# A change to a kernel

A Trainium2 kernel in raw Bass. Each change is traced through the code before it is run; then its result is given, and at the end why.

## The inputs

The reference program's inputs, by name, type and shape:

~~~text
dense_ctx: float32 [1024, 16]
ids: int32 [1024, 39]
tbl_0: float32 [1250, 16]
tbl_1: float32 [12500, 16]
tbl_2: float32 [125000, 16]
tbl_3: float32 [1000, 16]
tbl_4: float32 [125000, 16]
tbl_5: float32 [1250, 16]
tbl_6: float32 [125000, 16]
tbl_7: float32 [1250, 16]
tbl_8: float32 [125000, 16]
tbl_9: float32 [1000, 16]
tbl_10: float32 [125000, 16]
tbl_11: float32 [1250, 16]
tbl_12: float32 [125000, 16]
tbl_13: float32 [125000, 16]
tbl_14: float32 [1250, 16]
tbl_15: float32 [1250, 16]
tbl_16: float32 [125000, 16]
tbl_17: float32 [1000, 16]
tbl_18: float32 [125000, 16]
tbl_19: float32 [1000, 16]
tbl_20: float32 [12500, 16]
tbl_21: float32 [1000, 16]
tbl_22: float32 [1000, 16]
tbl_23: float32 [125000, 16]
tbl_24: float32 [1250, 16]
tbl_25: float32 [125000, 16]
tbl_26: float32 [125000, 16]
tbl_27: float32 [12500, 16]
tbl_28: float32 [1250, 16]
tbl_29: float32 [1000, 16]
tbl_30: float32 [1250, 16]
tbl_31: float32 [125000, 16]
tbl_32: float32 [125000, 16]
tbl_33: float32 [1250, 16]
tbl_34: float32 [1250, 16]
tbl_35: float32 [1000, 16]
tbl_36: float32 [12500, 16]
tbl_37: float32 [12500, 16]
tbl_38: float32 [1250, 16]
W_top1: float32 [208, 512]
b_top1: float32 [512]
W_top2: float32 [512, 256]
b_top2: float32 [256]
W_top3: float32 [256, 1]
L0_rec_W0: float32 [1521, 128]
L0_rec_W1: float32 [2496, 128]
~~~

## The kernel

This version passes the check below. Parts that the changes do not touch are left out, as marked.

~~~python
from contextlib import ExitStack
import numpy as np
import concourse.bass as bass
from concourse import mybir
ALU = mybir.AluOpType
ACT = mybir.ActivationFunctionType
AX = mybir.AxisListType
F32 = mybir.dt.float32
F32R = mybir.dt.float32r
BF16 = mybir.dt.bfloat16
I32 = mybir.dt.int32
P = 128
BATCH, FIELDS, DIM, MAPS = 1024, 39, 16, 128
NEXT = MAPS // 2
DENSE, TOP1, TOP2 = 16, 512, 256
BLOCKS = BATCH // P
QUARTERS = 4
TILES = BLOCKS * QUARTERS
DT = DIM // QUARTERS
BANK = 512
COLS = DT * P
PAIR = 2
WIDE = PAIR * COLS
PAIRS = FIELDS * (FIELDS + 1) // 2
FULL0 = PAIRS // P
REST = PAIRS - FULL0 * P
REST_AT = (0, 32, 64)
ROWS_R = REST_AT[-1] + REST
CH0 = FULL0 + 1
OWN = FULL0 - 1
PART = DIM - DT
CH1 = -(-FIELDS // 2)
FPAD = 2 * CH1
HALF = CH1 - 1
QUARTER = P // 4
SPREADS = ((QUARTER, NEXT, 0), (0, QUARTER, 1), (P - QUARTER, QUARTER, 1))
LOW_AT = 64
KR = LOW_AT + FPAD
TILE_EVENTS = "FFR0F0F0FVTVHVF"
FIRST_EVENTS = "FFRZFZFZFVTVHVF"
FIRST_TILES = 3
TOWER_AT = {1: (12, "M"), 2: (8, "N")}
AHEAD = {"F": 0, "H": 0, "V": 0, "0": 1, "Z": 1, "R": 1, "T": 2}
LAYER0, LAYER1, WHOLE, TOWER = "0ZR", "FHV", "0ZV", "MNY"
HEAD_EVENTS = [("T", 0), ("R", 0), ("Z", 0), ("Z", 0), ("T", 1), ("Z", 0)] + [("-", None)] * 3
TAIL_EVENTS = [("-", None)] * 6 + [(k, BLOCKS - 1) for k in TOWER]
RING = 4
XRING = 2
XSEL = 2
SLOTS = 2
NSPLIT = 8
NLOW = 4
NSQ = 4
NPROD = 10
FILL_LEAD = 3
MULT_LEAD = 4
ACT_LEAD = 2
ROUND_LEAD = 3
LOW_LEAD = 1
LAG0 = 3
LAG1 = 1
SPREAD_LEAD = 6
STORE_LAG = 3
RELU_LAG = 3
SUM_LAG = RELU_LAG + 3
DIRECT_PARTS, DIRECT_LAST = [(2, 4), (2, 6)], (3, 1)
CUR_PARTS, CUR_LAST = [(3, 3), (3, 5)], (0, 2)
LAY_OUT_AT = 33
GATHER_AT = 37
GATHER_END = 30
def layer_of(kind):
    return "1" if kind in LAYER1 else "0" if kind in LAYER0 else kind
def with_tower(tiles):
    found = []
    for q, events in enumerate(tiles):
        kinds = list(events)
        if q in TOWER_AT:
            at, kind = TOWER_AT[q]
            kinds.insert(at, kind)
        found.append("".join(kinds))
    return found
def block_events():
    return with_tower([TILE_EVENTS] * QUARTERS)
def first_block():
    return with_tower([FIRST_EVENTS] * FIRST_TILES + [TILE_EVENTS] * (QUARTERS - FIRST_TILES))
def plan():
    events, done = [], {}
    def add(kind, at):
        if kind in AHEAD and at >= TILES:
            return
        if kind in TOWER and at < 0:
            kind = "-"
        layer = layer_of(kind)
        if kind in "HR":
            events.append((kind, at, HALF - 1 if kind == "H" else FULL0))
            return
        n = done.get((layer, at), 0)
        done[layer, at] = n + 1
        events.append((kind, at, PAIR * n))
    for kind, tile in HEAD_EVENTS:
# ... lines 101 to 103 left out
        for kind in kinds:
# ... lines 105 to 108 left out
    for kind, b in TAIL_EVENTS:
        add(kind, b)
    return events
def pair_at():
    two = [(f, g) for g in range(FIELDS) for f in range(g)]
    own = [(f, f) for f in range(FIELDS)]
    two = two[:OWN * P] + own + two[OWN * P:]
    found = [[(r, two[c * P + r]) for r in range(P)] for c in range(FULL0)]
    rest = two[FULL0 * P:]
    found.append([(at + r, pair) for at in REST_AT for r, pair in enumerate(rest)])
    return found
def weight_rows():
    a = -np.ones((P, CH0), np.int64)
    b = -np.ones((P, CH0), np.int64)
    for c, rows in enumerate(pair_at()):
        for r, (f, g) in rows:
            a[r, c] = f * FIELDS + g
            if f != g:
                b[r, c] = g * FIELDS + f
    return a, b
def selections():
    sel = np.zeros((KR, CH0, P), np.float32)
    for c, rows in enumerate(pair_at()):
        for r, pair in rows:
            for f in pair:
                sel[f, c, r] = sel[LOW_AT + f, c, r] = 1
    return sel
def own_squares():
    fold = np.zeros((P, CH0, FIELDS), np.float32)
    for c, rows in enumerate(pair_at()):
        for r, (f, g) in rows:
            if c == FULL0 and r >= REST:
                continue
            for x in {f, g}:
                fold[r, c, x] = 2 if f == g else -1
    return fold
def build(nc, ids, tables, sel_in, fold_in, w0a_in, w0b_in, w1_in, dense_in, top1_in, b1_in, top2_in, b2_in,
          top3_in, eye_in, out):
    events = plan()
    n_ev = len(events)
    head = len(HEAD_EVENTS)
    per_block = sum(map(len, block_events()))
    block_at = [head + per_block * b for b in range(BLOCKS)]
    counted = {"fills": "T" + LAYER0 + TOWER, "slots": "T" + LAYER0 + TOWER, "copies": "T", "steps0": LAYER0,
               "splits": LAYER0 + "HV", "whole": WHOLE, "splits0": LAYER0, "splits1": "HV", "steps1": LAYER1,
               "native": "FH", "rounds": "HV", "low_v": "ZRHV", "low_p": "0"}
    upto = {}
    for name, kinds in counted.items():
        n, upto[name] = 0, []
        for kind, _, _ in events:
            n += kind in kinds
            upto[name].append(n)
    a_block = {name: to[block_at[2]] - to[block_at[1]] for name, to in upto.items()}
    assert not (a_block["slots"] % SLOTS or a_block["splits"] % NSPLIT or a_block["steps0"] % NSQ
                or a_block["steps1"] % NPROD or a_block["whole"] % NLOW)
    split_chunks = sorted({c for kind, _, c in events if kind == "V"})
    def through(name, e, i):
        return upto[name][e] + i * a_block[name]
    first, last, split_of = {}, {}, {}
    for e, (kind, tile, c) in enumerate(events):
        layer = layer_of(kind)
        first.setdefault((layer, tile), e)
        last[layer, tile] = e
        if kind in "HV":
            split_of[tile] = e
    def opens(e):
        return first[layer_of(events[e][0]), events[e][1]] == e
    def closes(e):
        return last[layer_of(events[e][0]), events[e][1]] == e
    def prod(e):
        return (upto["steps1"][e] - 1) % NPROD
    def half(e):
        return (upto["splits"][e] - 1) % NSPLIT
    def lo(e):
        return (upto["whole"][e] - 1) % NLOW
    def sq(e):
        return (upto["steps0"][e] - 1) % NSQ
    def slot_of(e):
        return slot[(upto["slots"][e] - 1) % SLOTS]
    def user_before(e, name, back):
        n = upto[name][e] - back
        return None if n < 1 else upto[name].index(n)
    with ExitStack() as ctx:
        def sb(name, shape, dt=F32):
            return ctx.enter_context(nc.sbuf_tensor(name, shape, dt))
        def sem(name):
            return ctx.enter_context(nc.semaphore(name))
        ids_now = sb("ids_now", [P, FIELDS], I32)
        ids_all = sb("ids_all", [P, BLOCKS, FIELDS], I32)
        rows = sb("rows", [P, FIELDS * DIM])
        rows_kept = sb("rows_kept", [P, DIM, FPAD])
        xrows = sb("xrows", [FPAD, XRING, COLS])
        xsel = sb("xsel", [KR, XSEL, COLS], F32R)
        maps = sb("maps", [P, 2, DIM + 1, P])
        squares = sb("squares", [P, NSQ, WIDE])
        products = sb("products", [P, NPROD, WIDE])
        zh = sb("zh", [P, NSPLIT, WIDE], F32R)
        zl = sb("zl", [P, NLOW, WIDE], F32R)
        w0h = sb("w0h", [P, CH0, MAPS], F32R)
        w0l = sb("w0l", [P, CH0, MAPS], F32R)
        w1 = sb("w1", [P, CH1, MAPS])
        w1x = sb("w1x", [P, 2, MAPS], F32R)
# ... lines 211 to 222 left out
        top3 = sb("top3", [P, TOP2 // P])
        b1 = sb("b1", [P, TOP1 // P])
        b2 = sb("b2", [P, TOP2 // P])
        y_row = sb("y_row", [1, P + BATCH])
        x_dram = nc.dram_tensor("x_dram", (RING, 2, CH1, COLS), F32, kind="Internal").ap()
        stage_sel = maps[:].rearrange("p a d b -> p (a d b)")[0:KR, 0:CH0 * P]
        stage_w0a = squares[:].rearrange("p a c -> p (a c)")[:, 0:CH0 * MAPS]
        stage_w0b = products[:, 0, 0:CH0 * MAPS]
        stage_own = stage_w0a[0:FIELDS, OWN * MAPS:(OWN + 1) * MAPS]
        psum = ctx.enter_context(nc.psum_tensor("psum", [P, 8, BANK], F32))
        slot = [psum[:, PAIR * s:PAIR * s + PAIR, :] for s in range(SLOTS)]
        acc = [psum[:, 4 + s, :] for s in range(2)]
        hid = psum[:, 6:8, :]
# ... lines 236 to 241 left out
        gathered = sem("gathered")
# ... lines 243 to 247 left out
        folded = sem("folded")
        w_ready = sem("w_ready")
        sel_ready = sem("sel_ready")
        filled = sem("filled")
        copied = sem("copied")
        x_split = sem("x_split")
        squared = sem("squared")
        multiplied = sem("multiplied")
        rounded = sem("rounded")
        low_v = sem("low_v")
        low_p = sem("low_p")
        split0_done = sem("split0_done")
        split1_done = sem("split1_done")
# ... lines 261 to 274 left out
        def timeline(engine, slots_of):
            for e in range(-max(FILL_LEAD, SPREAD_LEAD), block_at[loop_from]):
                slots_of(e, 0)
            with engine.Fori(0, loop_to - loop_from) as i:
                for e in range(block_at[loop_from], block_at[loop_from + 1]):
                    slots_of(e, i)
            for e in range(block_at[loop_to], n_ev + SUM_LAG):
                slots_of(e, 0)
        def wait_low(engine, e, i):
            if events[e][0] == "0":
                engine.wait_ge(low_p, through("low_p", e, i))
            else:
                engine.wait_ge(low_v, through("low_v", e, i))
        def wait_split(engine, e, i):
            if events[e][0] in LAYER0:
                engine.wait_ge(split0_done, through("splits0", e, i))
            else:
                engine.wait_ge(split1_done, through("splits1", e, i))
        def wait_read(engine, e, i):
            if events[e][0] == "F":
                engine.wait_ge(native_done, through("native", e, i))
            elif events[e][0] == "V":
                wait_low(engine, e, i)
            else:
                wait_split(engine, e, i)
        def wait_halves(engine, e, i):
            was = user_before(e, "splits", NSPLIT)
            if was is not None:
                wait_split(engine, was, i)
        def kind_of(e):
            return events[e][0] if 0 <= e < n_ev else None
        def tile_slot(e):
            if e < head:
                return -1, -1, -1
            b, at = min((e - head) // per_block, BLOCKS), e - head
            at -= b * per_block
            for q, kinds in enumerate(block_events()):
                if at < len(kinds):
                    return b, q, at
                at -= len(kinds)
            return b, QUARTERS, at
        def dims_of(which, tile):
            q = tile % QUARTERS
            at = q * DT + (q == QUARTERS - 1)
            return maps[:, which, at:at + DT, :].rearrange("p d b -> p (d b)")
        def place_of(e):
            return (e - head) // per_block, (e - head) % per_block
        @block.sync
        def _(sp):
# ... lines 324 to 336 left out
            def store_x(e, i):
                tile = events[e][1]
                sp.wait_ge(copied, through("copies", e, i))
                sp.dma_start(x_dram[tile % RING].rearrange("h n c -> (h n) c"),
                             xrows[:, tile % XRING, :]).then_inc(x_stored[tile % RING], 16)
            def load_dense(b, i):
                src = dense_in[b] if isinstance(i, int) else dense_in[bass.ds(b + i, 1)].rearrange("a d n -> (a d) n")
                sp.dma_start(feat_d[0:DENSE, :], src).then_inc(dense_loaded, 16)
            def slots_of(e, i):
                if kind_of(e - STORE_LAG) == "T":
                    store_x(e - STORE_LAG, i)
                if kind_of(e + SPREAD_LEAD) in tuple(LAYER1):
                    spread_x(e + SPREAD_LEAD, i)
                if kind_of(e - 1) == "M" and events[e - 1][1] + 1 < BLOCKS:
                    sp.wait_ge(filled, through("fills", e - 1, i))
                    load_dense(events[e - 1][1] + 1, i)
            sp.dma_start(ids_now[:], ids[0]).then_inc(ids_loaded, 16)
            sp.dma_start(stage_w0a, w0a_in).then_inc(w0_loaded, 16)
            sp.dma_start(stage_w0b, w0b_in).then_inc(w0_loaded, 16)
            sp.dma_start(fold[:], fold_in).then_inc(w0_loaded, 16)
            sp.dma_start(stage_sel, sel_in).then_inc(sel_loaded, 16)
            sp.dma_start(eye[:], eye_in).then_inc(sel_loaded, 16)
            sp.dma_start(w1[:].rearrange("p c m -> p (c m)"), w1_in).then_inc(w1_loaded, 16)
            sp.dma_start(ids_all[:], ids.rearrange("b p f -> p b f")).then_inc(all_loaded, 16)
            sp.dma_start(top1[:], top1_in).then_inc(top_loaded, 16)
# ... lines 362 to 370 left out
            sp.wait_ge(stored, 16)
        @block.gpsimd
        def _(pool):
            def gather(f):
                pool.indirect_dma_start(rows[:, f * DIM:(f + 1) * DIM], None, tables[f],
                                        bass.IndirectOffsetOnAxis(ap=ids_now[:, f:f + 1], axis=0)).then_inc(gathered, 16)
            def low0(e, i):
                was = user_before(e, "whole", NLOW)
                if was is not None:
                    wait_split(pool, was, i)
                pool.wait_ge(squared, through("steps0", e, i))
                pool.tensor_tensor(zl[:, lo(e), :], squares[:, sq(e), :], zh[:, half(e), :].bitcast(F32),
                                   ALU.subtract).then_inc(low_p, 1)
            def free_slots(b, lo, hi):
                return [at for at in range(lo, hi) if kind_of(block_at[b] + at + LOW_LEAD) != "0"]
            def gathers_at(b, at):
                late = free_slots(1, GATHER_AT, per_block)
                early = free_slots(min(b, 1), 0, GATHER_END)
                before = 0 if b == 0 else len(late)
                if at in late and b + 2 < BLOCKS:
                    n, of = late.index(at), len(late) + len(free_slots(1, 0, GATHER_END))
                elif at in early and b + 1 < BLOCKS:
                    n, of = before + early.index(at), before + len(early)
                else:
                    return ()
                return range(FIELDS * n // of, FIELDS * (n + 1) // of)
            def slots_of(e, i):
                b, at = place_of(e)
                if e >= head and at == GATHER_AT and b + 2 < BLOCKS:
                    pool.wait_ge(laid_out, b + 2 + i)
                if kind_of(e + LOW_LEAD) == "0":
                    low0(e + LOW_LEAD, i)
                if e < head or b >= BLOCKS:
                    return
                for f in gathers_at(b, at):
                    gather(f)
            pool.wait_ge(ids_loaded, 16)
            for f in range(FIELDS):
                gather(f)
            pool.wait_ge(laid_out, 1)
            timeline(pool, slots_of)
        @block.vector
        def _(dve):
            rows_df = rows[:].rearrange("p (f d) -> p d f", d=DIM)
            def lay_out(b, i):
                dve.wait_ge(gathered, 16 * FIELDS * (b + 1) + i * (16 * FIELDS))
                if b > 0:
                    dve.wait_ge(filled, through("fills", first["T", QUARTERS * b - 1], i))
                if b + 1 < BLOCKS:
                    at = (b + 1) * FIELDS + i * FIELDS
                    flat = ids_all[:].rearrange("p b f -> p (b f)")
                    dve.tensor_copy(ids_now[:], flat[:, at:at + FIELDS] if isinstance(i, int) else
                                    flat[:, bass.ds(at, FIELDS)])
                dve.tensor_copy(rows_kept[:, :, FIELDS:FPAD], rows_df[:, :, HALF:HALF + 1])
                dve.tensor_copy(rows_kept[:, :, 0:FIELDS], rows_df).then_inc(laid_out, 1)
            def split_x(e, i):
                tile = events[e][1]
                dve.wait_ge(copied, through("copies", e, i))
                dve.tensor_tensor(xsel[LOW_AT:KR, tile % XSEL, :], slot_of(e)[0:FPAD, 0, :],
                                  xsel[0:FPAD, tile % XSEL, :].bitcast(F32), ALU.subtract).then_inc(x_split, 1)
            def multiply(e, i):
                _, tile, _ = events[e]
                if opens(e):
                    dve.wait_ge(hid_ready, tile + 1 + i * QUARTERS)
                uses = sum(k in LAYER1 and prod(x) == prod(e) for x, (k, _, _) in enumerate(events[:e + 1]))
                dve.wait_ge(spread[prod(e)], 48 * uses + i * (48 * a_block["steps1"] // NPROD))
                to = products[:, prod(e), :].rearrange("p (a b) -> p a b", a=PAIR)
                dve.tensor_tensor(to, to, hid[:, tile % 2:tile % 2 + 1, :].to_broadcast([P, PAIR, COLS]),
                                  ALU.mult).then_inc(multiplied, 1)
            def low0(e, i):
                was = user_before(e, "whole", NLOW)
                if was is not None:
                    wait_split(dve, was, i)
                dve.wait_ge(squared, through("steps0", e, i))
                dve.tensor_tensor(zl[:, lo(e), :], squares[:, sq(e), :], zh[:, half(e), :].bitcast(F32),
                                  ALU.subtract).then_inc(low_v, 1)
            def low_rest(e, i):
                dve.wait_ge(squared, through("steps0", e, i))
                to = zh[REST_AT[2]:ROWS_R, half(e), 0:COLS]
                dve.tensor_tensor(to, squares[REST_AT[2]:ROWS_R, sq(e), 0:COLS], to.bitcast(F32),
                                  ALU.subtract).then_inc(low_v, 1)
            def low1(e, i):
                was = user_before(e, "whole", NLOW)
                if was is not None:
                    wait_split(dve, was, i)
                dve.wait_ge(rounded, through("rounds", e, i))
                dve.tensor_tensor(zl[:, lo(e), :], products[:, prod(e), :], zh[:, half(e), :].bitcast(F32),
                                  ALU.subtract).then_inc(low_v, 1)
            def low_last(e, i):
                dve.wait_ge(rounded, through("rounds", e, i))
                to = zh[NEXT:P, half(e), 0:COLS]
                dve.tensor_tensor(to, products[NEXT:P, prod(e), COLS:WIDE], to.bitcast(F32),
                                  ALU.subtract).then_inc(low_v, 1)
            def sum_part(which, lo, n, b, i, ready, part):
                dve.wait_ge(ready, QUARTERS * b + QUARTERS - 1 + i * QUARTERS)
                dims = maps[lo:P, which, :, n * NEXT:n * NEXT + NEXT]
                dve.tensor_reduce(dims[:, PART, :], dims[:, 0:PART, :].rearrange("p d b -> p b d"), AX.X,
                                  ALU.add).then_inc(part, 1)
            def sum_last(which, feat, lo, b, i, ready, part, feats):
                dve.wait_ge(ready, QUARTERS * (b + 1) + i * QUARTERS)
                dve.wait_ge(part, 2 * (b + 1) + i * 2)
                if b > 0:
                    dve.wait_ge(filled, through("fills", first["M", b - 1], i))
                dve.tensor_reduce(feat[lo:P, :], maps[lo:P, which, PART:].rearrange("p d b -> p b d"), AX.X,
                                  ALU.add).then_inc(feats, 1)
            def slots_of(e, i):
                b, at = place_of(e)
                if kind_of(e + LOW_LEAD) == "Z":
                    low0(e + LOW_LEAD, i)
                if kind_of(e + LOW_LEAD) == "R":
                    low_rest(e + LOW_LEAD, i)
                if kind_of(e + LOW_LEAD) == "H":
                    low_last(e + LOW_LEAD, i)
                if kind_of(e + LOW_LEAD) == "V":
                    low1(e + LOW_LEAD, i)
                if kind_of(e + MULT_LEAD) in tuple(LAYER1):
                    multiply(e + MULT_LEAD, i)
                if kind_of(e + LOW_LEAD) == "T":
                    split_x(e + LOW_LEAD, i)
                if e >= head and at == LAY_OUT_AT and b + 1 < BLOCKS:
                    lay_out(b + 1, i)
                sums(e, i)
            def sums(e, i):
                b, q, at = tile_slot(e)
                if (q, at) in DIRECT_PARTS:
                    sum_part(0, NEXT, DIRECT_PARTS.index((q, at)), b, i, direct_ready, direct_part)
                if (q, at) == DIRECT_LAST:
                    sum_last(0, feat_d, NEXT, b, i, direct_ready, direct_part, direct_feats)
                if (q, at) in CUR_PARTS:
                    sum_part(1, 0, CUR_PARTS.index((q, at)), b, i, cur_ready, cur_part)
                if (q, at) == CUR_LAST and b > 0:
                    sum_last(1, feat_c, 0, b - 1, i, cur_ready, cur_part, cur_feats)
            dve.memset(act2[:], 0.0).then_inc(top2_act, 1)
            dve.memset(xsel[:].bitcast(F32), 0.0)
            dve.memset(w1x[NEXT:P, 1, :].bitcast(F32), 0.0)
            dve.memset(feat_d[0:NEXT, :], 0.0).then_inc(setup_v, 1)
            w0h_flat = w0h[:].rearrange("p c m -> p (c m)")
            w0l_flat = w0l[:].rearrange("p c m -> p (c m)")
            rest_l = slice(REST_AT[1], REST_AT[1] + REST)
            dve.wait_ge(w0_loaded, 48)
            dve.tensor_tensor(stage_w0a, stage_w0a, stage_w0b, ALU.add).then_inc(setup_v, 1)
            dve.wait_ge(setup_v, 2)
            dve.tensor_scalar(stage_w0a, stage_w0a, 0.5, None, ALU.mult).then_inc(setup_v, 1)
            dve.wait_ge(sel_loaded, 32)
            dve.tensor_copy(sel[:].rearrange("p s m -> p (s m)"), stage_sel).then_inc(sel_ready, 1)
            dve.wait_ge(folded, 1)
            dve.tensor_copy(stage_own, acc[0][0:FIELDS, 0:MAPS]).then_inc(setup_v, 1)
            dve.wait_ge(setup_v, 4)
            dve.tensor_copy(w0h_flat, stage_w0a).then_inc(setup_v, 1)
            dve.wait_ge(w1_loaded, 16)
            dve.tensor_copy(w1x[:, 0, :], w1[:, HALF, :]).then_inc(setup_v, 1)
            for n, c in enumerate(split_chunks):
                dve.tensor_copy(w1h[:, n], w1[:, c:c + PAIR, :]).then_inc(setup_v, 1)
            dve.wait_ge(setup_v, 6 + len(split_chunks))
            for n, c in enumerate(split_chunks):
                dve.tensor_tensor(w1l[:, n], w1[:, c:c + PAIR, :], w1h[:, n].bitcast(F32), ALU.subtract)
            dve.tensor_tensor(w1x[0:NEXT, 1, :], w1[0:NEXT, HALF, :], w1x[0:NEXT, 0, :].bitcast(F32), ALU.subtract)
            dve.tensor_tensor(w0l_flat, stage_w0a, w0h_flat.bitcast(F32), ALU.subtract).then_inc(setup_v, 1)
            dve.wait_ge(setup_v, 7 + len(split_chunks))
            dve.tensor_copy(w0h[rest_l, FULL0, :], w0l[rest_l, FULL0, :].bitcast(F32)).then_inc(w_ready, 1)
            dve.wait_ge(all_loaded, 16)
            lay_out(0, 0)
            timeline(dve, slots_of)
        @block.scalar
        def _(act):
            def copy_out(e, i):
                tile = events[e][1]
                act.wait_ge(filled, through("fills", e, i))
                if tile >= XSEL:
                    act.wait_ge(filled, through("fills", last["0", tile - XSEL], i))
                act.copy(xsel[0:FPAD, tile % XSEL, :], slot_of(e)[0:FPAD, 0, :])
                if tile >= XRING:
                    n = (tile - XRING) // RING + 1
                    act.wait_ge(x_stored[(tile - XRING) % RING], 16 * n + i * 16)
                act.copy(xrows[:, tile % XRING, :], slot_of(e)[0:FPAD, 0, :]).then_inc(copied, 1)
            def square(e, i):
                act.wait_ge(filled, through("fills", e, i))
                was = user_before(e, "steps0", NSQ)
                if was is not None:
                    wait_low(act, was, i)
                wait_halves(act, e, i)
                r, n = (ROWS_R, 1) if events[e][0] == "R" else (P, PAIR)
                src = slot_of(e)[0:r, 0:n, :].rearrange("p a b -> p (a b)")
                act.activation(squares[0:r, sq(e), 0:n * COLS], src, ACT.Square)
                act.activation(zh[0:r, half(e), 0:n * COLS], src, ACT.Square).then_inc(squared, 1)
            def round_high(e, i):
                act.wait_ge(multiplied, through("steps1", e, i))
                wait_halves(act, e, i)
                act.copy(zh[:, half(e), :], products[:, prod(e), :]).then_inc(rounded, 1)
            def round_last(e, i):
                act.wait_ge(multiplied, through("steps1", e, i))
                wait_halves(act, e, i)
                act.copy(zh[:, half(e), 0:COLS], products[:, prod(e), COLS:WIDE]).then_inc(rounded, 1)
            def relu0(tile, i):
                a = acc[tile % 2]
                wait_split(act, last["0", tile], i)
                if tile >= 2:
                    act.wait_ge(multiplied, through("steps1", last["1", tile - 2], i))
                act.activation(hid[0:NEXT, tile % 2, :], a[0:NEXT], ACT.Relu)
                act.activation(hid[NEXT:P, tile % 2, :], a[0:NEXT], ACT.Relu).then_inc(hid_ready, 1)
                if tile >= QUARTERS and tile % QUARTERS == 0:
                    act.wait_ge(direct_feats, tile // QUARTERS + i)
                act.activation(dims_of(0, tile)[NEXT:P], a[NEXT:P], ACT.Relu).then_inc(direct_ready, 1)
            def relu1(tile, i):
                wait_split(act, split_of[tile], i)
                act.wait_ge(native_done, through("native", last["1", tile], i))
                if tile >= QUARTERS and tile % QUARTERS == 0:
                    act.wait_ge(cur_feats, tile // QUARTERS + i)
                act.activation(dims_of(1, tile), acc[tile % 2], ACT.Relu).then_inc(cur_ready, 1)
            def copy_y(e, b, i):
                at = (b + 1) * P + i * P
                to = y_row[:, at:at + P] if isinstance(i, int) else y_row[:, bass.ds(at, P)]
                act.copy(to, slot_of(e)[0:1, 1, 0:P]).then_inc(y_ready, 1)
            def tower(e, i):
                kind, b, _ = events[e]
                act.wait_ge(filled, through("fills", e, i))
                if kind == "M":
                    for m in range(TOP1 // P):
                        ins = act.activation(act1[:, m, :], slot_of(e)[:, 0, m * P:(m + 1) * P], ACT.Relu,
                                             bias=b1[:, m:m + 1])
                    ins.then_inc(top1_act, 1)
                    copy_y(e, b - 1, i)
                if kind == "N":
                    for m in range(TOP2 // P):
                        ins = act.activation(act2[:, m, :], slot_of(e)[:, 0, m * P:(m + 1) * P], ACT.Relu,
                                             bias=b2[:, m:m + 1])
                    ins.then_inc(top2_act, 1)
                if kind == "Y":
                    copy_y(e, b, i)
            def slots_of(e, i):
                for tile in range(TILES):
                    if last["0", tile] + RELU_LAG == e:
                        relu0(tile, i)
                    if last["1", tile] + 1 == e:
                        relu1(tile, i)
                if kind_of(e + ROUND_LEAD) == "H":
                    round_last(e + ROUND_LEAD, i)
                if kind_of(e + ROUND_LEAD) == "V":
                    round_high(e + ROUND_LEAD, i)
                if kind_of(e + ACT_LEAD) in ("M", "N", "Y"):
                    tower(e + ACT_LEAD, i)
                if kind_of(e + ACT_LEAD) in tuple(LAYER0):
                    square(e + ACT_LEAD, i)
                if kind_of(e + ACT_LEAD) == "T":
                    copy_out(e + ACT_LEAD, i)
# ... lines 616 to 621 left out
        def _(pe):
            def third_layer(e, b, i):
                pe.wait_ge(top2_act, b + 2 + i)
                for q in range(TOP2 // P):
                    ins = pe.matmul(slot_of(e)[0:1, 1, 0:P], top3[:, q:q + 1], act2[:, q, :],
                                    start=(q == 0), stop=(q == TOP2 // P - 1))
                return ins
            def fill(e, i):
                kind, tile, c = events[e]
                was = user_before(e, "slots", SLOTS)
                if was is not None:
                    of, b = events[was][:2]
                    if of == "T":
                        pe.wait_ge(x_split, through("copies", was, i))
                    elif of in LAYER0:
                        pe.wait_ge(squared, through("steps0", was, i))
                    elif of == "M":
                        pe.wait_ge(y_ready, b + 1 + i)
                    else:
                        pe.wait_ge(top2_act, b + 2 + i)
                to = slot_of(e)
                if kind == "Y":
                    third_layer(e, tile, i).then_inc(filled, 1)
                    return
                if kind == "M":
                    third_layer(e, tile - 1, i)
                    pe.wait_ge(dense_loaded, 16 * (tile + 1) + i * 16)
                    pe.wait_ge(direct_feats, tile + 1 + i)
                    pe.wait_ge(cur_feats, tile + 1 + i)
                    for m in range(TOP1 // P):
                        for q, f in enumerate((feat_c, feat_d)):
                            ins = pe.matmul(to[:, 0, m * P:(m + 1) * P], top1[:, q, m * P:(m + 1) * P], f[:],
                                            start=(q == 0), stop=(q == 1))
                    ins.then_inc(filled, 1)
                    return
                if kind == "N":
                    pe.wait_ge(top1_act, tile + 1 + i)
                    for m in range(TOP2 // P):
                        for q in range(TOP1 // P):
                            ins = pe.matmul(to[:, 0, m * P:(m + 1) * P], top2[:, q, m * P:(m + 1) * P], act1[:, q, :],
                                            start=(q == 0), stop=(q == TOP1 // P - 1))
                    ins.then_inc(filled, 1)
                    return
                if kind == "T":
                    pe.wait_ge(laid_out, tile // QUARTERS + 1 + i)
                    flat = rows_kept[:].rearrange("p d f -> p (d f)")
                    for d in range(DT):
                        at, n = (tile % QUARTERS * DT + d) * FPAD, 2 * FPAD if d == 0 else FPAD
                        ins = pe.transpose(to[0:n, 0, d * P:(d + 1) * P], flat[:, at:at + n], eye[:])
                    ins.then_inc(filled, 1)
                    return
                if opens(e):
                    pe.wait_ge(x_split, through("copies", first["T", tile], i))
                for n in range(1 if kind == "R" else PAIR):
                    r = ROWS_R if kind == "R" else P
                    ins = pe.matmul(to[0:r, n, :], sel[:, c + n, 0:r], xsel[:, tile % XSEL, :],
                                    start=True, stop=True)
                ins.then_inc(filled, 1)
            def wait_acc(e, i):
                kind, tile, _ = events[e]
                if opens(e) and kind in LAYER0 and tile >= 2:
                    pe.wait_ge(cur_ready, tile - 1 + i * QUARTERS)
                if opens(e) and kind in LAYER1:
                    pe.wait_ge(direct_ready, tile + 1 + i * QUARTERS)
            def native(e, i):
                kind, tile, c = events[e]
                wait_acc(e, i)
                pe.wait_ge(multiplied, through("steps1", e, i))
                chunks = range(1 if kind == "H" else PAIR)
                for n in chunks:
                    ins = pe.matmul(acc[tile % 2], w1[:, c + n, :], products[:, prod(e), n * COLS:(n + 1) * COLS],
                                    start=(opens(e) and n == 0), stop=(closes(e) and n == chunks[-1]))
                ins.then_inc(native_done, 1)
            def high0(e, i):
                _, tile, c = events[e]
                pe.wait_ge(squared, through("steps0", e, i))
                for n in range(PAIR):
                    for w in (w0h, w0l):
                        pe.matmul(acc[tile % 2], w[:, c + n, :], zh[:, half(e), n * COLS:(n + 1) * COLS],
                                  start=False, stop=False)
            def low0(e, i):
                _, tile, c = events[e]
                wait_low(pe, e, i)
                for n in range(PAIR):
                    ins = pe.matmul(acc[tile % 2], w0h[:, c + n, :], zl[:, lo(e), n * COLS:(n + 1) * COLS],
                                    start=False, stop=(closes(e) and n == PAIR - 1))
                ins.then_inc(split0_done, 1)
            def rest0(e, i):
                _, tile, c = events[e]
                wait_acc(e, i)
                wait_low(pe, e, i)
                pe.matmul(acc[tile % 2], w0h[0:ROWS_R, c, :], zh[0:ROWS_R, half(e), 0:COLS],
                          start=True, stop=False).then_inc(split0_done, 1)
            def last1(e, i):
                tile = events[e][1]
                wait_low(pe, e, i)
                for n in range(2):
                    ins = pe.matmul(acc[tile % 2], w1x[:, n, :], zh[:, half(e), 0:COLS], start=False, stop=False)
                ins.then_inc(split1_done, 1)
            def high1(e, i):
                _, tile, c = events[e]
                pe.wait_ge(rounded, through("rounds", e, i))
                for n in range(PAIR):
                    for w in (w1h, w1l):
                        pe.matmul(acc[tile % 2], w[:, split_chunks.index(c), n, :],
                                  zh[:, half(e), n * COLS:(n + 1) * COLS], start=False, stop=False)
            def low1(e, i):
                _, tile, c = events[e]
                wait_low(pe, e, i)
                for n in range(PAIR):
                    ins = pe.matmul(acc[tile % 2], w1h[:, split_chunks.index(c), n, :],
                                    zl[:, lo(e), n * COLS:(n + 1) * COLS], start=False, stop=False)
                ins.then_inc(split1_done, 1)
            def slots_of(e, i):
                if kind_of(e - LAG0) in ("0", "Z"):
                    low0(e - LAG0, i)
                if kind_of(e) == "R":
                    rest0(e, i)
                if kind_of(e - LAG1) == "H":
                    last1(e - LAG1, i)
                if kind_of(e - LAG1) == "V":
                    low1(e - LAG1, i)
                if kind_of(e) in ("F", "H"):
                    native(e, i)
                if kind_of(e) in ("0", "Z"):
                    high0(e, i)
                if kind_of(e) == "V":
                    high1(e, i)
                if kind_of(e + FILL_LEAD) in tuple("T" + LAYER0 + TOWER):
                    fill(e + FILL_LEAD, i)
            pe.wait_ge(setup_v, 3)
            for c in range(CH0):
                ins = pe.matmul(acc[0][0:FIELDS, 0:MAPS], fold[:, c, :], stage_w0a[:, c * MAPS:(c + 1) * MAPS],
                                start=(c == 0), stop=(c == CH0 - 1))
            ins.then_inc(folded, 1)
            pe.wait_ge(sel_ready, 1)
            pe.wait_ge(w_ready, 1)
            pe.wait_ge(top_loaded, 5 * 16)
            timeline(pe, slots_of)
def kernel(**inputs):
# ... lines 762 to 765 left out
    def given(name, a):
        a = np.ascontiguousarray(a)
        arrays[name] = a
        return nc.dram_tensor(name, a.shape, mybir.dt.from_np(a.dtype), kind="ExternalInput").ap()
    def rows_of(w, index):
        w = np.concatenate([w, np.zeros((1, w.shape[1]), w.dtype)])
        return w[index].reshape(index.shape[0], -1)
    w0 = np.asarray(inputs["L0_rec_W0"])
    w1 = np.asarray(inputs["L0_rec_W1"])
# ... lines 775 to 784 left out
    args = [
# ... lines 786 to 799 left out
        nc.dram_tensor("y_dram", (1, BATCH), F32, kind="ExternalOutput").ap(),
# ... lines 801 to 805 left out
~~~

## The check

Each version is built for the chip and then run in the instruction-level simulator with its race detector on. The run must end, and the outputs must be finite and agree with the reference within bounds. A version can fail by a data race, a semaphore race, a deadlock, NaN or inf, wrong values, a read of memory that it has not written, or a refusal by the build. The simulator fills memory that was never written with NaN and refuses most reads of bytes that still belong to an earlier tile.

## Change 1, to the kernel above

~~~diff
--- before.py
+++ after.py
@@ -36,29 +36,29 @@
 SPREADS = ((QUARTER, NEXT, 0), (0, QUARTER, 1), (P - QUARTER, QUARTER, 1))
 LOW_AT = 64
 KR = LOW_AT + FPAD
-TILE_EVENTS = "FFR0F0F0FVTVHVF"
-FIRST_EVENTS = "FFRZFZFZFVTVHVF"
+TILE_EVENTS = "FVR0F0V0FHTVFFF"
+FIRST_EVENTS = "FFR0F0F0FHTFFFF"
 FIRST_TILES = 3
 TOWER_AT = {1: (12, "M"), 2: (8, "N")}
-AHEAD = {"F": 0, "H": 0, "V": 0, "0": 1, "Z": 1, "R": 1, "T": 2}
-LAYER0, LAYER1, WHOLE, TOWER = "0ZR", "FHV", "0ZV", "MNY"
-HEAD_EVENTS = [("T", 0), ("R", 0), ("Z", 0), ("Z", 0), ("T", 1), ("Z", 0)] + [("-", None)] * 3
+AHEAD = {"F": 0, "H": 0, "V": 0, "W": 0, "0": 1, "R": 1, "T": 2}
+LAYER0, LAYER1, SPLIT1, WHOLE, TOWER = "0R", "FHVW", "HVW", "0VW", "MNY"
+HEAD_EVENTS = [("T", 0), ("R", 0), ("0", 0), ("0", 0), ("T", 1), ("0", 0)] + [("-", None)] * 3
 TAIL_EVENTS = [("-", None)] * 6 + [(k, BLOCKS - 1) for k in TOWER]
 RING = 4
 XRING = 2
 XSEL = 2
 SLOTS = 2
 NSPLIT = 8
-NLOW = 4
-NSQ = 4
+NLOW = 6
 NPROD = 10
 FILL_LEAD = 3
 MULT_LEAD = 4
 ACT_LEAD = 2
 ROUND_LEAD = 3
 LOW_LEAD = 1
+LOWP_LEAD = 2
 LAG0 = 3
-LAG1 = 1
+LAG1 = 2
 SPREAD_LEAD = 6
 STORE_LAG = 3
 RELU_LAG = 3
@@ -150,8 +150,8 @@
     per_block = sum(map(len, block_events()))
     block_at = [head + per_block * b for b in range(BLOCKS)]
     counted = {"fills": "T" + LAYER0 + TOWER, "slots": "T" + LAYER0 + TOWER, "copies": "T", "steps0": LAYER0,
-               "splits": LAYER0 + "HV", "whole": WHOLE, "splits0": LAYER0, "splits1": "HV", "steps1": LAYER1,
-               "native": "FH", "rounds": "HV", "low_v": "ZRHV", "low_p": "0"}
+               "splits": LAYER0 + SPLIT1, "whole": WHOLE, "splits0": LAYER0, "splits1": SPLIT1, "steps1": LAYER1,
+               "native": "FH", "rounds": SPLIT1, "low_v": "0RW", "low_p": "HV"}
     upto = {}
     for name, kinds in counted.items():
         n, upto[name] = 0, []
@@ -159,9 +159,8 @@
             n += kind in kinds
             upto[name].append(n)
     a_block = {name: to[block_at[2]] - to[block_at[1]] for name, to in upto.items()}
-    assert not (a_block["slots"] % SLOTS or a_block["splits"] % NSPLIT or a_block["steps0"] % NSQ
-                or a_block["steps1"] % NPROD or a_block["whole"] % NLOW)
-    split_chunks = sorted({c for kind, _, c in events if kind == "V"})
+    assert not (a_block["slots"] % SLOTS or a_block["splits"] % NSPLIT or a_block["steps1"] % NPROD or a_block["whole"] % NLOW)
+    split_chunks = sorted({c for kind, _, c in events if kind in "VW"})
     def through(name, e, i):
         return upto[name][e] + i * a_block[name]
     first, last, split_of = {}, {}, {}
@@ -169,7 +168,7 @@
         layer = layer_of(kind)
         first.setdefault((layer, tile), e)
         last[layer, tile] = e
-        if kind in "HV":
+        if kind in SPLIT1:
             split_of[tile] = e
     def opens(e):
         return first[layer_of(events[e][0]), events[e][1]] == e
@@ -181,8 +180,6 @@
         return (upto["splits"][e] - 1) % NSPLIT
     def lo(e):
         return (upto["whole"][e] - 1) % NLOW
-    def sq(e):
-        return (upto["steps0"][e] - 1) % NSQ
     def slot_of(e):
         return slot[(upto["slots"][e] - 1) % SLOTS]
     def user_before(e, name, back):
@@ -200,7 +197,6 @@
         xrows = sb("xrows", [FPAD, XRING, COLS])
         xsel = sb("xsel", [KR, XSEL, COLS], F32R)
         maps = sb("maps", [P, 2, DIM + 1, P])
-        squares = sb("squares", [P, NSQ, WIDE])
         products = sb("products", [P, NPROD, WIDE])
         zh = sb("zh", [P, NSPLIT, WIDE], F32R)
         zl = sb("zl", [P, NLOW, WIDE], F32R)
@@ -226,7 +222,7 @@
         y_row = sb("y_row", [1, P + BATCH])
         x_dram = nc.dram_tensor("x_dram", (RING, 2, CH1, COLS), F32, kind="Internal").ap()
         stage_sel = maps[:].rearrange("p a d b -> p (a d b)")[0:KR, 0:CH0 * P]
-        stage_w0a = squares[:].rearrange("p a c -> p (a c)")[:, 0:CH0 * MAPS]
+        stage_w0a = products[:, 1, 0:CH0 * MAPS]
         stage_w0b = products[:, 0, 0:CH0 * MAPS]
         stage_own = stage_w0a[0:FIELDS, OWN * MAPS:(OWN + 1) * MAPS]
         psum = ctx.enter_context(nc.psum_tensor("psum", [P, 8, BANK], F32))
@@ -251,6 +247,7 @@
         filled = sem("filled")
         copied = sem("copied")
         x_split = sem("x_split")
+        high0_ready = sem("high0_ready")
         squared = sem("squared")
         multiplied = sem("multiplied")
         rounded = sem("rounded")
@@ -281,7 +278,7 @@
             for e in range(block_at[loop_to], n_ev + SUM_LAG):
                 slots_of(e, 0)
         def wait_low(engine, e, i):
-            if events[e][0] == "0":
+            if events[e][0] in "HV":
                 engine.wait_ge(low_p, through("low_p", e, i))
             else:
                 engine.wait_ge(low_v, through("low_v", e, i))
@@ -293,7 +290,7 @@
         def wait_read(engine, e, i):
             if events[e][0] == "F":
                 engine.wait_ge(native_done, through("native", e, i))
-            elif events[e][0] == "V":
+            elif events[e][0] in "VW":
                 wait_low(engine, e, i)
             else:
                 wait_split(engine, e, i)
@@ -374,15 +371,20 @@
             def gather(f):
                 pool.indirect_dma_start(rows[:, f * DIM:(f + 1) * DIM], None, tables[f],
                                         bass.IndirectOffsetOnAxis(ap=ids_now[:, f:f + 1], axis=0)).then_inc(gathered, 16)
-            def low0(e, i):
+            def low1(e, i):
                 was = user_before(e, "whole", NLOW)
                 if was is not None:
                     wait_split(pool, was, i)
-                pool.wait_ge(squared, through("steps0", e, i))
-                pool.tensor_tensor(zl[:, lo(e), :], squares[:, sq(e), :], zh[:, half(e), :].bitcast(F32),
+                pool.wait_ge(rounded, through("rounds", e, i))
+                pool.tensor_tensor(zl[:, lo(e), :], products[:, prod(e), :], zh[:, half(e), :].bitcast(F32),
+                                   ALU.subtract).then_inc(low_p, 1)
+            def low_last(e, i):
+                pool.wait_ge(rounded, through("rounds", e, i))
+                to = zh[NEXT:P, half(e), 0:COLS]
+                pool.tensor_tensor(to, products[NEXT:P, prod(e), COLS:WIDE], to.bitcast(F32),
                                    ALU.subtract).then_inc(low_p, 1)
             def free_slots(b, lo, hi):
-                return [at for at in range(lo, hi) if kind_of(block_at[b] + at + LOW_LEAD) != "0"]
+                return [at for at in range(lo, hi) if kind_of(block_at[b] + at + LOWP_LEAD) not in ("H", "V")]
             def gathers_at(b, at):
                 late = free_slots(1, GATHER_AT, per_block)
                 early = free_slots(min(b, 1), 0, GATHER_END)
@@ -398,8 +400,10 @@
                 b, at = place_of(e)
                 if e >= head and at == GATHER_AT and b + 2 < BLOCKS:
                     pool.wait_ge(laid_out, b + 2 + i)
-                if kind_of(e + LOW_LEAD) == "0":
-                    low0(e + LOW_LEAD, i)
+                if kind_of(e + LOWP_LEAD) == "H":
+                    low_last(e + LOWP_LEAD, i)
+                if kind_of(e + LOWP_LEAD) == "V":
+                    low1(e + LOWP_LEAD, i)
                 if e < head or b >= BLOCKS:
                     return
                 for f in gathers_at(b, at):
@@ -442,12 +446,12 @@
                 if was is not None:
                     wait_split(dve, was, i)
                 dve.wait_ge(squared, through("steps0", e, i))
-                dve.tensor_tensor(zl[:, lo(e), :], squares[:, sq(e), :], zh[:, half(e), :].bitcast(F32),
-                                  ALU.subtract).then_inc(low_v, 1)
+                dve.tensor_tensor(zl[:, lo(e), :], slot_of(e).rearrange("p a b -> p (a b)"),
+                                  zh[:, half(e), :].bitcast(F32), ALU.subtract).then_inc(low_v, 1)
             def low_rest(e, i):
                 dve.wait_ge(squared, through("steps0", e, i))
                 to = zh[REST_AT[2]:ROWS_R, half(e), 0:COLS]
-                dve.tensor_tensor(to, squares[REST_AT[2]:ROWS_R, sq(e), 0:COLS], to.bitcast(F32),
+                dve.tensor_tensor(to, slot_of(e)[REST_AT[2]:ROWS_R, 0, :], to.bitcast(F32),
                                   ALU.subtract).then_inc(low_v, 1)
             def low1(e, i):
                 was = user_before(e, "whole", NLOW)
@@ -455,11 +459,6 @@
                     wait_split(dve, was, i)
                 dve.wait_ge(rounded, through("rounds", e, i))
                 dve.tensor_tensor(zl[:, lo(e), :], products[:, prod(e), :], zh[:, half(e), :].bitcast(F32),
-                                  ALU.subtract).then_inc(low_v, 1)
-            def low_last(e, i):
-                dve.wait_ge(rounded, through("rounds", e, i))
-                to = zh[NEXT:P, half(e), 0:COLS]
-                dve.tensor_tensor(to, products[NEXT:P, prod(e), COLS:WIDE], to.bitcast(F32),
                                   ALU.subtract).then_inc(low_v, 1)
             def sum_part(which, lo, n, b, i, ready, part):
                 dve.wait_ge(ready, QUARTERS * b + QUARTERS - 1 + i * QUARTERS)
@@ -475,13 +474,11 @@
                                   ALU.add).then_inc(feats, 1)
             def slots_of(e, i):
                 b, at = place_of(e)
-                if kind_of(e + LOW_LEAD) == "Z":
+                if kind_of(e + LOW_LEAD) == "0":
                     low0(e + LOW_LEAD, i)
                 if kind_of(e + LOW_LEAD) == "R":
                     low_rest(e + LOW_LEAD, i)
-                if kind_of(e + LOW_LEAD) == "H":
-                    low_last(e + LOW_LEAD, i)
-                if kind_of(e + LOW_LEAD) == "V":
+                if kind_of(e + LOW_LEAD) == "W":
                     low1(e + LOW_LEAD, i)
                 if kind_of(e + MULT_LEAD) in tuple(LAYER1):
                     multiply(e + MULT_LEAD, i)
@@ -545,14 +542,11 @@
                 act.copy(xrows[:, tile % XRING, :], slot_of(e)[0:FPAD, 0, :]).then_inc(copied, 1)
             def square(e, i):
                 act.wait_ge(filled, through("fills", e, i))
-                was = user_before(e, "steps0", NSQ)
-                if was is not None:
-                    wait_low(act, was, i)
                 wait_halves(act, e, i)
                 r, n = (ROWS_R, 1) if events[e][0] == "R" else (P, PAIR)
                 src = slot_of(e)[0:r, 0:n, :].rearrange("p a b -> p (a b)")
-                act.activation(squares[0:r, sq(e), 0:n * COLS], src, ACT.Square)
-                act.activation(zh[0:r, half(e), 0:n * COLS], src, ACT.Square).then_inc(squared, 1)
+                act.activation(zh[0:r, half(e), 0:n * COLS], src, ACT.Square).then_inc(high0_ready, 1)
+                act.activation(src, src, ACT.Square).then_inc(squared, 1)
             def round_high(e, i):
                 act.wait_ge(multiplied, through("steps1", e, i))
                 wait_halves(act, e, i)
@@ -605,7 +599,7 @@
                         relu1(tile, i)
                 if kind_of(e + ROUND_LEAD) == "H":
                     round_last(e + ROUND_LEAD, i)
-                if kind_of(e + ROUND_LEAD) == "V":
+                if kind_of(e + ROUND_LEAD) in ("V", "W"):
                     round_high(e + ROUND_LEAD, i)
                 if kind_of(e + ACT_LEAD) in ("M", "N", "Y"):
                     tower(e + ACT_LEAD, i)
@@ -634,7 +628,7 @@
                     if of == "T":
                         pe.wait_ge(x_split, through("copies", was, i))
                     elif of in LAYER0:
-                        pe.wait_ge(squared, through("steps0", was, i))
+                        wait_low(pe, was, i)
                     elif of == "M":
                         pe.wait_ge(y_ready, b + 1 + i)
                     else:
@@ -694,7 +688,7 @@
                 ins.then_inc(native_done, 1)
             def high0(e, i):
                 _, tile, c = events[e]
-                pe.wait_ge(squared, through("steps0", e, i))
+                pe.wait_ge(high0_ready, through("steps0", e, i))
                 for n in range(PAIR):
                     for w in (w0h, w0l):
                         pe.matmul(acc[tile % 2], w[:, c + n, :], zh[:, half(e), n * COLS:(n + 1) * COLS],
@@ -733,19 +727,19 @@
                                     zl[:, lo(e), n * COLS:(n + 1) * COLS], start=False, stop=False)
                 ins.then_inc(split1_done, 1)
             def slots_of(e, i):
-                if kind_of(e - LAG0) in ("0", "Z"):
+                if kind_of(e - LAG0) == "0":
                     low0(e - LAG0, i)
                 if kind_of(e) == "R":
                     rest0(e, i)
                 if kind_of(e - LAG1) == "H":
                     last1(e - LAG1, i)
-                if kind_of(e - LAG1) == "V":
+                if kind_of(e - LAG1) in ("V", "W"):
                     low1(e - LAG1, i)
                 if kind_of(e) in ("F", "H"):
                     native(e, i)
-                if kind_of(e) in ("0", "Z"):
+                if kind_of(e) == "0":
                     high0(e, i)
-                if kind_of(e) == "V":
+                if kind_of(e) in ("V", "W"):
                     high1(e, i)
                 if kind_of(e + FILL_LEAD) in tuple("T" + LAYER0 + TOWER):
                     fill(e + FILL_LEAD, i)
~~~

### Trace

1. The hunks, in order.
- Event strings: the tile becomes `FVR0F0V0FHTVFFF` and the first tiles `FFR0F0F0FHTFFFF`. `Z` goes, `W` is declared. `NLOW` goes 4 to 6, `NSQ` goes, `LOWP_LEAD=2` is new, `LAG1` goes 1 to 2.
- Counters: `low_v` counts `0RW`, `low_p` counts `HV`; `splits1`, `rounds` and `split_of` use `HVW`.
- `squares` and `sq` go; `stage_w0a` moves to `products[:, 1]`; semaphore `high0_ready` is added.
- `wait_low` and `wait_read` follow the new kinds.
- Pool takes `low1` and `low_last`, and the free gather slots change.
- Vector reads the squares from the PSUM slot.
- Scalar writes `zh`, then squares the slot in place.
- PE: a fill over a layer-0 slot waits on the low step; `high0` waits on `high0_ready`.

2. Chunk coverage. Both strings hold ten layer-1 letters. H takes `HALF - 1` = 18 and returns early; the nine others get c = 0, 2, ..., 16. V sits at n = 1, 3, 5, so `split_chunks` = [2, 6, 10], three entries. The old string put V at n = 5, 6, 7, also three. The constants 6+3 and 7+3 on `setup_v` still match. F opens layer 1 at 0 and closes at 14, and H runs `native` on chunk 18 and `last1` on chunk 19. No W occurs, so Vector's `low1` is never emitted.

3. Ring divisibility. Per regular block: slots 4·5+2 = 22, splits 32, steps1 40, whole 24. 22%2, 32%8, 40%10 and 24%6 are all 0. The assert holds.

4. Staging. `CH0 * MAPS` = 7·128 = 896, within WIDE = 1024. Could a spread overwrite `products[:, 1]` while it is still staging? The last reader is the `w0l_flat` subtraction; `dve.wait_ge(setup_v, 7 + len(split_chunks))` follows it before `w_ready`. The folding matmuls end at `folded`, which Vector awaits earlier. PE enters its timeline after `pe.wait_ge(w_ready, 1)`. A spread needs stored x, which follows `copied`, which follows a T fill. spread_x itself is left out; `store_x` shows the chain up to the store.

5. In-place squaring. The first activation reads `src` into `zh`; the second reads and rewrites `src` in fp32, a PSUM write the Trainium skill's PSUM page permits for ScalarE with a 4-byte dtype. Does `squared` cover `zh`? ScalarE is described there as a strict FIFO queue, and engine-attached updates fire on completion; the two instructions run in sequence on one engine, and `squared` sits on the later. The earlier only reads the slot, so it leaves nothing stale for the second. `high0` needs only `zh`, whose writer carries `high0_ready`, and R increments it too, so `through("steps0", e, i)` is exact.

6. Slot reuse. Could PE refill a slot while Vector reads it? Fill now has `elif of in LAYER0: wait_low(pe, was, i)`, hence `low_v` for both 0 and R. Vector waited on `squared`, so Scalar's in-place write is finished as well. Different slots are banks 0–1 and 2–3; accumulators are 4 and 5. That ordering also keeps two engines off one bank.

7. Does that longer wait deadlock? Head: fill(3) at PE slot 0 waits for R(1), low at Vector slot 0, squared at Scalar slot −1, filled at PE slot −2. Fill T1(4) at PE slot 1 waits for low of 2 at Vector slot 1; fill(5) at PE 2 waits for 3 at Vector 2. Regular tile: fill(5) at PE 2 waits Vector 1; fill(7) at PE 4 waits Vector 2; T(10) at PE 7 waits Vector 4; next R at PE 14 waits Vector 6. With N at 8, its fill at PE 5 waits for event 5's low at Vector 4. With M at 12, PE 9 waits Vector 6. Each chain goes backwards.

8. Vector's far wait: `multiply` on an opening F sits 4 slots early and waits on `hid_ready`. In the head, Vector 5 waits Scalar 8, which waits PE 8 for `low0(5)`. That needs Vector 4 and nothing from Pool. In a regular tile Vector 11 waits Scalar 10, PE 10, Vector 6.

9. Pool. V at e: multiply at e−4, round at e−3, `low1` at e−2, PE high at e, PE low at e+2. V11's low matmuls are at PE 13, before the closing F at 14; H at 11. Both precede `stop`, and `relu1` waits for both counters. Operands are SBUF only, so the no-PSUM rule for GpSimd is kept.

10. Pool's stall: slot 37 waits for `laid_out`, from Vector slot 33. Vector 33 multiplies event 37, whose spread waits for the product user ten back (event 21, Pool 19). No Pool slot of 37 or later is needed. Early gathers end before 30. The filled T of tile 4b+3 is event 25, before 33.

11. `free_slots` skips positions two before H or V. Each call partitions 39 fields by index over the same list, so all 39 are gathered for block 1, the middle blocks and block 7, whose late part was issued in block 5.

12. Ring `zl`: two writers, one pool. Both wait `wait_split` on the user six back, the same letter one tile earlier (for V1, PE slot 3 of the prior tile). `wait_split` selects split0 or split1 by kind, and both counters rise in PE order: R at e, 0 at e+3; H and V at e+2. The `zh` ring of eight is likewise one regular tile.

13. Products: `wait_read` for V uses `low_p`; Scalar's rounding preceded it through `rounded`. H waits for split1, after its native matmul on PE.

14. Last tile. Dropped events leave F V F V F H V F F F. V at 6 has PE low at 8, before the close at 9. V18 reuses R2's half and event 3's `zl`; both finished by PE 6 of tile 30. The tail's event count equals the old one.

15. Low-rest: `slot_of(e)[64:76, 0, :]` was written by the R fill and its square, since ROWS_R = 64+12 = 76. Vector takes one PSUM input, as required.

16. Space: 16 KiB per partition freed, 8 KiB added. Kernel and plan are partly left out; nothing printed conflicts.

17. No fault was found. The riskiest new access is Vector's read of the in-place squared slot against the next fill, closed by `wait_low(pe, was, i)`. The forecast is that it passes.

Verdict before the run: it passes the check (chance of passing: 83 in 100).

### Result

The version failed with a data race.

~~~text
RaceCondition: Serialization hazard (Pool instruction with Q7 core 4 reading SBUF partitions 64-79 then Pool instruction with Q7 core 0 reading SBUF partitions 64-79): the earlier instruction completes at semaphore $106 >= 768 and engine Pool has only waited for $106 >= 624 when the current instruction issues; two Q7 cores both reading, or both writing, the same 16 SBUF partitions at the same time can corrupt data and hang the Pool engine (seen on trn2 hardware). Make the Pool engine wait for the earlier instruction's completion before it issues the current one.
Earlier instruction:
I-1016 :  PL DMACopy out=[dt.float32@rows_set+128:[[624, 128], [1, 16]]] in=[dt.float32@tbl_8_dram_set:[[16, 125000], [1, 16]], dt.int32@ids_now_set+8:[[39, 128], [1, 1]], R[Pool_last_index_1014]] queue=qPoolDynamic mode=Copy oob_is_err=True cce_op=AluOpType.bypass single_packet=False ant_dge_precooked=False  update:S[gathered]+=16
Current instruction:
I-1018 :  PL TensorTensor wait:S[rounded]>=1 out=[dt.float32r@zh_set+524288:[[8192, 64], [1, 512]]] in=[dt.float32@products_set+660992:[[10240, 64], [1, 512]], dt.float32@zh_set+524288:[[8192, 64], [1, 512]]] op=AluOpType.subtract  update:S[low_p]++1
~~~

## Trying a fix

I-1016 is `gather(8)`: 8·16 = 128 in `rows`, index column 8. It completes at 16·48 = 768; Pool has knowledge only of 16·39 = 624, the first block's gathers. I-1018 is Pool's new `low_last` for the first H: sixth product (5·1024 + 512), ninth split (half 0), starting at partition 64. A compute instruction counts Q7 cores from its start partition, so core 0 serves 64-79, which core 4 reads for the gather. Moving H into `low_p` set this off. For the reported pair, the subtraction must leave Pool or wait out all gathers. It cannot simply start at 0, since the lower half keeps the rounded values. Vector is chosen; `low_v`, `wait_low` and the slot call must follow. Pool's other compute, `low1`, starts at 0 and matches the gather's cores.

~~~diff
--- before.py
+++ after.py
@@ -152,5 +152,5 @@
     counted = {"fills": "T" + LAYER0 + TOWER, "slots": "T" + LAYER0 + TOWER, "copies": "T", "steps0": LAYER0,
                "splits": LAYER0 + SPLIT1, "whole": WHOLE, "splits0": LAYER0, "splits1": SPLIT1, "steps1": LAYER1,
-               "native": "FH", "rounds": SPLIT1, "low_v": "0RW", "low_p": "HV"}
+               "native": "FH", "rounds": SPLIT1, "low_v": "0RHW", "low_p": "V"}
     upto = {}
     for name, kinds in counted.items():
@@ -279,5 +279,5 @@
                 slots_of(e, 0)
         def wait_low(engine, e, i):
-            if events[e][0] in "HV":
+            if events[e][0] == "V":
                 engine.wait_ge(low_p, through("low_p", e, i))
             else:
@@ -379,9 +379,4 @@
                 pool.tensor_tensor(zl[:, lo(e), :], products[:, prod(e), :], zh[:, half(e), :].bitcast(F32),
                                    ALU.subtract).then_inc(low_p, 1)
-            def low_last(e, i):
-                pool.wait_ge(rounded, through("rounds", e, i))
-                to = zh[NEXT:P, half(e), 0:COLS]
-                pool.tensor_tensor(to, products[NEXT:P, prod(e), COLS:WIDE], to.bitcast(F32),
-                                   ALU.subtract).then_inc(low_p, 1)
             def free_slots(b, lo, hi):
                 return [at for at in range(lo, hi) if kind_of(block_at[b] + at + LOWP_LEAD) not in ("H", "V")]
@@ -401,6 +396,4 @@
                 if e >= head and at == GATHER_AT and b + 2 < BLOCKS:
                     pool.wait_ge(laid_out, b + 2 + i)
-                if kind_of(e + LOWP_LEAD) == "H":
-                    low_last(e + LOWP_LEAD, i)
                 if kind_of(e + LOWP_LEAD) == "V":
                     low1(e + LOWP_LEAD, i)
@@ -461,4 +454,9 @@
                 dve.tensor_tensor(zl[:, lo(e), :], products[:, prod(e), :], zh[:, half(e), :].bitcast(F32),
                                   ALU.subtract).then_inc(low_v, 1)
+            def low_last(e, i):
+                dve.wait_ge(rounded, through("rounds", e, i))
+                to = zh[NEXT:P, half(e), 0:COLS]
+                dve.tensor_tensor(to, products[NEXT:P, prod(e), COLS:WIDE], to.bitcast(F32),
+                                  ALU.subtract).then_inc(low_v, 1)
             def sum_part(which, lo, n, b, i, ready, part):
                 dve.wait_ge(ready, QUARTERS * b + QUARTERS - 1 + i * QUARTERS)
@@ -479,4 +477,6 @@
                 if kind_of(e + LOW_LEAD) == "R":
                     low_rest(e + LOW_LEAD, i)
+                if kind_of(e + LOW_LEAD) == "H":
+                    low_last(e + LOW_LEAD, i)
                 if kind_of(e + LOW_LEAD) == "W":
                     low1(e + LOW_LEAD, i)
~~~

Pool no longer computes from partition 64, so its remaining subtraction uses the same core for each partition as the gathers. Vector issues 0, R and H one slot ahead in event order, so `low_v` counts stay exact. H at 9 is taken at Vector 8 and needs Scalar 6 and Vector 5, which point backwards, while `last1` waits at PE 11. No space is added. A later fault of the in-place squaring or the rings could still be hidden. Chance of passing: 85 in 100.

The patched version passed the check.

The run confirms that with H on Vector the check finds no core clash and no fault it had hidden; the patched version was not run on a chip. This cures the fault but gives up Pool's share of H. "must leave Pool or wait out all gathers" is too narrow: a subtraction from partition 0 into a destination other than `zh` would also match the cores. `free_slots` still skips H's positions, now needlessly.

## Why change 1 failed

The deciding rule comes from the message: two Q7 cores may not read, or write, the same 16 partitions unless Pool has waited for the earlier instruction. Before the change `low_last` ran on `dve`, and Pool's only tensor instruction, `low0`, covered all partitions, so each core kept its own.

A chip could fail too: the message says the clash can corrupt data and hang the Pool engine, as seen on trn2 hardware.

The trace in hindsight. Step 9 fell short by omission; what it states is true. It closed Pool's new work with "Operands are SBUF only, so the no-PSUM rule for GpSimd is kept", checking which memory was used but not where the operands start. The line `to = zh[NEXT:P, half(e), 0:COLS]` on `pool` shows a start of 64, against the gathers' `ids_now[:, f:f + 1]`, a start of 0.

Step 11 divided the 39 fields over the slots correctly but only asked whether all 39 were issued, not what each Pool neighbour does. In block 0 the early range has 28 free slots, because 7 and 22 are skipped, so slots 0 to 6 issue 39·7//28 = 9 gathers just ahead of the first `low_last` at slot 7. Pool itself has no wait on `gathered`, and `rounded` orders Scalar before the subtraction but says nothing about these gathers.

Step 12's "the same letter one tile earlier" holds only for regular tiles; a first tile has three `whole` users, not six. Step 17 inherits step 9's gap, and its forecast was wrong. The counts in steps 2 and 3 hold; step 2's coverage of chunks 18 and 19 is the same in the patched version, where H's low step differs only in its engine, its lead and its counter.

To carry over. When a compute instruction moves to Pool, compare the start partition of each operand with those of the Pool instructions that can be in flight with it, issued before or after it, gathers included. Where different cores would both read, or both write, the same 16 partitions, look for a wait on the earlier one's completion before the later one issues.
